# A change to a kernel

A Trainium2 kernel in raw Bass. Each change is traced through the code before it is run; then its result is given, and at the end why.

## The inputs

The reference program's inputs, by name, type and shape:

~~~text
x: float32 [16, 100, 512]
ctx_2048: float32 [16, 361, 512]
mask_Bx1xSxS2_ff0: float32 [16, 1, 100, 361]
L0_xattn_Wq: float32 [512, 512]
L0_xattn_bq: float32 [512]
L0_xattn_Wk: float32 [512, 128]
L0_xattn_bk: float32 [128]
L0_xattn_Wv: float32 [512, 128]
L0_xattn_bv: float32 [128]
L0_xattn_Wo: float32 [512, 512]
L0_xattn_bo: float32 [512]
L0_xattn_gamma: float32 [512]
L0_xattn_beta: float32 [512]
L1_xattn_w_q: float32 [512, 512]
L1_xattn_w_k: float32 [512, 512]
L1_xattn_w_v: float32 [512, 512]
L1_xattn_w_o: float32 [512, 512]
L1_xattn_alpha: float32 []
~~~

## The kernel

This version passes the check below. Parts that the changes do not touch are left out, as marked.

~~~python
from contextlib import ExitStack
import concourse.bass as bass
from concourse import mybir
F32 = mybir.dt.float32
F32R = mybir.dt.float32r
ACT = mybir.ActivationFunctionType
ALU = mybir.AluOpType
AX = mybir.AxisListType
B, L, S, H = 16, 100, 361, 512
NH, KVH, HD = 32, 8, 16
J = NH // KVH
P = 128
KT = H // P
SP2 = S + 1
SC = 3
LAST = S - 2 * P
JL = J * L
EPS = 1e-6
LOOP = (2, 14)
STEPS = (-2, B + 2)
# ... lines 21 to 28 stand in the diff
def upto(count):
    return min(count, B) if isinstance(count, int) else count
def emptied(bank, piece, i):
# ... lines 32 to 34 left out
        behind, before = divmod(at - back, len(users))
# ... lines 36 to 40 left out
def wait(eng, sem, value):
    if not (isinstance(value, int) and value <= 0):
        eng.wait_ge(sem, value)
def hold(eng, sem, value):
    wait(eng, sem, value)
    if not isinstance(value, int):
        eng.nop(nofuse=True)
def ring(b, par, dmas=1):
    return (8 * b - 8 * par + 16) * dmas
def run_steps(nc, eng, body, after=None):
# ... lines 51 to 61 left out
def build(nc, xT_d, x_d, ctxT_d, ctx_d, mask_d, maskT_d, wq_d, wk_d, wv_d, wo_d, bq_d, bk_d, bv_d,
          bo_d, gamma_d, beta_d, w1q_d, w1k_d, w1v_d, w1o_d, alpha_d, out_d):
    with ExitStack() as ctx:
        def sb(name, shape, dt=F32):
            return ctx.enter_context(nc.sbuf_tensor(name, shape, dt))
        def sem(name):
            return ctx.enter_context(nc.semaphore(name))
# ... lines 69 to 71 left out
        work = ctx.enter_context(nc.psum_tensor("work", [P, 2, 512], F32))
        wq_h, wq_l = sb("wq_h", [P, KT, H], F32R), sb("wq_l", [P, KT, H], F32R)
        wk_h, wk_l = sb("wk_h", [P, KT, P], F32R), sb("wk_l", [P, KT, P], F32R)
        wv_h, wv_l = sb("wv_h", [P, KT, P], F32R), sb("wv_l", [P, KT, P], F32R)
        m_h, m_l = sb("m_h", [P, KT, H], F32R), sb("m_l", [P, KT, H], F32R)
        n_w = sb("n_w", [P, KT, H])
        wo_w = sb("wo_w", [P, J, H])
        bq_b, gamma_b, beta_b, bo_b = (sb(n, [L, H]) for n in ("bq_b", "gamma_b", "beta_b", "bo_b"))
# ... lines 80 to 86 stand in the diff
        xT = sb("xT", [P, KT * L])
        cT = sb("cT", [P, KT * SP2])
        x_h, x_l = sb("x_h", [P, JL], F32R), sb("x_l", [P, JL], F32R)
        c_h, c_l = sb("c_h", [P, KT * SP2], F32R), sb("c_l", [P, KT * SP2], F32R)
        q_n = sb("q_n", [L, H])
        q_h, q_l = sb("q_h", [P, JL], F32R), sb("q_l", [P, JL], F32R)
        k_h, k_l = sb("k_h", [P, SP2], F32R), sb("k_l", [P, SP2], F32R)
        vT = sb("vT", [P, SP2])
        va = [sb(f"va{p}", [P, SC, KVH, 2 * HD]) for p in range(2)]
        qs = [sb(f"qs{p}", [66, KVH, JL], F32R) for p in range(2)]
        ks = [sb(f"ks{p}", [66, KVH, SC * P], F32R) for p in range(2)]
        mask_n = [sb(f"mask_n{p}", [L, S]) for p in range(2)]
# ... lines 99 to 102 left out
        pr = sb("pr", [P, 4, SC, JL])
        o_s = [sb(f"o_s{h}", [P, JL]) for h in range(2)]
        o_n, r_b = sb("o_n", [P, JL]), sb("r_b", [P, JL])
# ... lines 106 to 109 left out
        nm1, s1, ra0, ra = sb("nm1", [L, 1]), sb("s1", [L, 1]), sb("ra0", [L, 1]), sb("ra", [L, 1])
        p1, p1_t = sb("p1", [L, SP2]), sb("p1_t", [P, SC, L])
# ... lines 112 to 117 left out
        prep_act, prep_dve, prep_pool, prep_pe = sem("prep_act"), sem("prep_dve"), sem("prep_pool"), sem("prep_pe")
        x_in = sem("x_in")
        c_in = sem("c_in")
        c4_in = sem("c4_in")
        xh_ok, xl_ok, ch_ok, cl_ok = (sem(n) for n in ("xh_ok", "xl_ok", "ch_ok", "cl_ok"))
        q_mm, q_nat, q_tr, qh_ok, ql_ok = (sem(n) for n in ("q_mm", "q_nat", "q_tr", "qh_ok", "ql_ok"))
        k_mm, kh_ok, kl_ok = sem("k_mm"), sem("kh_ok"), sem("kl_ok")
        v_mm, vT_ok, v_tr, va_ok = sem("v_mm"), sem("vT_ok"), sem("v_tr"), sem("va_ok")
        k_out, q_out = sem("k_out"), sem("q_out")
# ... lines 127 to 130 left out
        m_tr, mh_ok, ml_ok = sem("m_tr"), sem("mh_ok"), sem("ml_ok")
# ... lines 132 to 137 left out
        ot_in, r_ok, on_ok = sem("ot_in"), sem("r_ok"), sem("on_ok")
        xn_in, xb_ok = sem("xn_in"), sem("xb_ok")
        y_mm, y_ok, st_ok, mv_ok, ve_ok, rstd_ok, xc_ok, xg_ok, x1_ok = (
            sem(n) for n in ("y_mm", "y_ok", "st_ok", "mv_ok", "ve_ok", "rstd_ok", "xc_ok", "xg_ok", "x1_ok"))
        x1_tr, x1h_ok, x1l_ok = sem("x1_tr"), sem("x1h_ok"), sem("x1l_ok")
        xm_mm, xm_ok, xm_tr, xmt_ok = sem("xm_mm"), sem("xm_ok"), sem("xm_tr"), sem("xmt_ok")
        s1_mm, nm_ok, p1_ok, ra0_ok, ra_ok = (sem(n) for n in ("s1_mm", "nm_ok", "p1_ok", "ra0_ok", "ra_ok"))
        p1_tr, p1t_ok, cn_in, cx_mm, cxt_ok = (sem(n) for n in ("p1_tr", "p1t_ok", "cn_in", "cx_mm", "cxt_ok"))
# ... lines 146 to 149 left out
        def _(sp):
# ... lines 151 to 158 left out
            sp.dma_start(bk_c[:, :], bk_d).then_inc(w_in[1], 16)
# ... lines 160 to 167 left out
            def step(i, par, has):
                odd = 1 - par
                def stack_in(b, p, half):
                    gs = slice(4 * half, 4 * half + 4)
                    for r in range(4):
                        sp.dma_start(ks[p][HD * r:HD * (r + 1), gs, 0:SP2].bitcast(F32),
# ... lines 174 to 178 left out
                def maxima_in(b, half, stack):
                    hold(sp, mh_ok, 2 * b + half + 1)
                    hold(sp, ml_ok, 2 * b + half + 1)
                    for row, t in ((64, mt_h[half]), (65, mt_l[half])):
# ... lines 183 to 196 stand in the diff
                    sp.dma_start(cT[:, :], ctxT_d[b, :, :]).then_inc(c_in, 16)
                if has(0):
                    maxima_in(i, 1, qs[par])
                if has(2):
                    b = i + 2
                    hold(sp, a_mx, NH * (i + 1))
                    sp.dma_start(mask_n[par][:, :], mask_d[b, :, :]).then_inc(mn_in[par], 16)
                if has(-1):
                    b = i - 1
                    hold(sp, os_ok, 2 * b + 2)
                    sp.dma_start(o_dr[odd, P:2 * P, :], o_s[1][:, :]).then_inc(os_out[1], 16)
                    hold(sp, xg_ok, b)
                    sp.dma_start(y[:, :], x_d[b, :, :]).then_inc(xn_in, 16)
# ... lines 210 to 216 stand in the diff
                if has(1):
                    hold(sp, sc_add, 16 * i)
                    hold(sp, sc_pool, 8 * i)
                    sp.dma_start(mask_t[odd][:, :, :], maskT_d[i + 1, :, :, :]).then_inc(mt_in[odd], 16)
                if has(-1):
                    b = i - 1
                    hold(sp, ch_ok, upto(i + 3))
                    hold(sp, cl_ok, upto(i + 3))
                    hold(sp, s1_mm, b)
                    sp.dma_start(cT[:, :], ctxT_d[b, :, :]).then_inc(c4_in, 16)
                    hold(sp, cx_mm, b)
                    sp.dma_start(ctx_n[:, :, :], ctx_d[b, :, :, :]).then_inc(cn_in, 16)
                if has(-2):
                    b = i - 2
                    hold(sp, res_ok, b + 1)
# ... lines 232 to 238 left out
                if has(2):
# ... lines 240 to 243 left out
                    sp.dma_start(q_dr[par, 0, :, :], q_h[:, :].bitcast(F32)).then_inc(q_out, 16)
                    sp.dma_start(q_dr[par, 1, :, :], q_l[:, :].bitcast(F32)).then_inc(q_out, 16)
                    hold(sp, kh_ok, b + 1)
                    hold(sp, kl_ok, b + 1)
                    sp.dma_start(k_dr[par, 0, :, :], k_h[:, :].bitcast(F32)).then_inc(k_out, 16)
                    sp.dma_start(k_dr[par, 1, :, :], k_l[:, :].bitcast(F32)).then_inc(k_out, 16)
# ... lines 250 to 257 left out
        def _(pe):
            bank_read = dict(p1t_ok=p1t_ok, cxt_ok=cxt_ok, res_ok=res_ok, ml_ok=ml_ok, va_ok=va_ok, x1l_ok=x1l_ok,
                             xmt_ok=xmt_ok, p1_ok=p1_ok, q_nat=q_nat, kl_ok=kl_ok, ql_ok=ql_ok, vT_ok=vT_ok,
# ... lines 261 to 263 left out
            pe.wait_ge(prep_dve, 4)
            pe.wait_ge(prep_pool, 9)
            for j in range(J):
                nc.tensor.matmul(o_ps[0:L, :], bv_b[:, :], wo_w[:, j, :], start=(j == 0), stop=False)
            nc.tensor.matmul(o_ps[0:L, :], ones[0:1, :], bo_r[:, :], start=False, stop=True).then_inc(prep_pe, 1)
            def after(i):
                n = i - STEPS[0]
                pe.wait_ge(w_in[2 + n], 32)
# ... lines 272 to 281 stand in the diff
                                              start=(o == 0), stop=(o == KT - 1))
                    mm.then_inc(prep_pe, 1)
                if n == 1:
# ... lines 285 to 289 left out
            def step(i, par, has):
                odd = 1 - par
                def bank(w, piece):
                    name, count = emptied(w, piece, i)
                    wait(pe, bank_read.get(name), count)
                    return work[:, w, :]
                def scores(g):
# ... lines 297 to 310 left out
                def heads(n0, n1):
                    if not has(1):
                        return
                    b = i + 1
                    for n in range(n0, n1):
                        g, j = n // J, n % J
                        if n % (NH // 2) == 0:
                            pe.wait_ge(st_in[n // (NH // 2)], 128 * (b + 1))
                        wait(pe, a_mx, NH * b + n - 1)
                        nc.tensor.matmul(mx_ps[0:L, n % 2, 0:SP2], qs[odd][0:64, g, L * j:L * (j + 1)],
                                         ks[odd][0:64, g, 0:SP2], start=True, stop=True).then_inc(a_mm, 1)
                def values(off, half):
                    if not has(off):
                        return
                    b, p = i + off, (par + off) % 2
                    pe.wait_ge(ex_ok, 8 * b + 4 * half + 4)
                    if half == 0:
                        pe.wait_ge(va_ok, 2 * (b + 1))
                    wait(pe, os_ok, 2 * b + half)
                    for c in range(SC):
                        k = P if c < 2 else LAST
                        for q in range(4):
                            mm = nc.tensor.matmul(o_ps[32 * q:32 * (q + 1), 0:JL], va[p][0:k, c, 4 * half + q, :],
                                                  pr[0:k, q, c, :], start=(c == 0), stop=(c == SC - 1))
                    mm.then_inc(pv_mm, 1)
                def turn_maxima(off, half, w, piece):
                    if not has(off):
                        return
                    b, p = i + off, (par + off) % 2
                    pe.wait_ge(a_mx, NH * b + 16 * (half + 1))
                    dst = bank(w, piece)
                    nc.tensor.matmul(dst[0:16, 0:L], mx[p][:, 16 * half:16 * half + 16], ident[0:L, 0:L],
                                     is_transpose=True, start=True, stop=True).then_inc(m_tr, 1)
                def turn4(w, piece, src, done):
                    dst = bank(w, piece)
                    for j in range(KT):
                        mm = nc.tensor.matmul(dst[:, L * j:L * (j + 1)], src(j), ident[0:L, 0:L],
                                              is_transpose=True, start=True, stop=True)
                    mm.then_inc(done, 1)
                def q_part(k0, k1):
                    if not has(2):
                        return
                    if k0 == 0:
                        pe.wait_ge(xh_ok, i + 3)
                        pe.wait_ge(xl_ok, i + 3)
                        bank(1, "q")
                    for k in range(k0, k1):
                        xs = slice(L * k, L * (k + 1))
                        mm = product(work[0:L, 1, :], x_h[:, xs], x_l[:, xs], wq_h[:, k, :], wq_l[:, k, :], k, KT - 1)
                    if k1 == KT:
                        mm.then_inc(q_mm, 1)
                def ctx_part(piece, w_h, w_l, k0, k1, done):
                    if not has(2):
                        return
                    if k0 == 0:
                        pe.wait_ge(ch_ok, i + 3)
                        pe.wait_ge(cl_ok, i + 3)
                        bank(1, piece)
                    for k in range(k0, k1):
                        cs = slice(SP2 * k, SP2 * (k + 1))
                        mm = product(work[:, 1, 0:SP2], w_h[:, k, :], w_l[:, k, :], c_h[:, cs], c_l[:, cs], k, KT - 1)
                    if k1 == KT:
                        mm.then_inc(done, 1)
                def cx_part(t0, t1):
                    if not has(-2):
                        return
                    if t0 == 0:
                        pe.wait_ge(p1t_ok, 2 * (i - 1))
                        pe.wait_ge(cn_in, 16 * (i - 1))
                        bank(0, "cx")
                    for t in range(t0, t1):
                        for c in range(SC):
                            k = P if c < 2 else LAST
                            mm = nc.tensor.matmul(work[:, 0, L * t:L * (t + 1)], ctx_n[0:k, c, P * t:P * (t + 1)],
                                                  p1_t[0:k, c, :], start=(c == 0), stop=(c == SC - 1))
                    if t1 == KT:
                        mm.then_inc(cx_mm, 1)
                def d_part(k0, k1):
                    if not has(-2):
                        return
                    if k0 == 0:
                        pe.wait_ge(cxt_ok, i - 1)
                        bank(0, "d")
                    for k in range(k0, k1):
                        mm = nc.tensor.matmul(work[0:L, 0, :], turned[:, L * k:L * (k + 1)], n_w[:, k, :],
                                              start=(k == 0), stop=(k == KT - 1))
                    if k1 == KT:
                        mm.then_inc(d_mm, 1)
                def y_part(j0, j1):
# ... lines 400 to 408 stand in the diff
                        mm.then_inc(y_mm, 1)
                def xm_part(k0, k1):
                    if not has(-1):
                        return
                    if k0 == 0:
                        pe.wait_ge(x1h_ok, i)
                        pe.wait_ge(x1l_ok, i)
                        bank(0, "xm")
                    for k in range(k0, k1):
                        xs = slice(L * k, L * (k + 1))
                        mm = product(work[0:L, 0, :], x_h[:, xs], x_l[:, xs], m_h[:, k, :], m_l[:, k, :], k, KT - 1)
                    if k1 == KT:
                        mm.then_inc(xm_mm, 1)
                def s1_part(k0, k1):
                    if not has(-1):
                        return
                    if k0 == 0:
                        pe.wait_ge(xmt_ok, i)
                        pe.wait_ge(c4_in, 16 * i)
                        bank(0, "s1")
                    for k in range(k0, k1):
                        mm = nc.tensor.matmul(work[0:L, 0, 0:SP2], turned[:, L * k:L * (k + 1)],
# ... lines 431 to 442 stand in the diff
                        k = P if c < 2 else LAST
# ... lines 444 to 450 stand in the diff
                        k = P if c < 2 else LAST
# ... lines 452 to 517 stand in the diff
        def _(dve):
            st = pr[:, :, :, :].rearrange("p a b c -> p (a b c)")
            V = nc.vector
            dve.wait_ge(prep_act, 1)
            V.tensor_tensor(wq_l[:, :, :].rearrange("p a b -> p (a b)"), st[:, 0:2048],
                            wq_h[:, :, :].rearrange("p a b -> p (a b)").bitcast(F32), ALU.subtract).then_inc(prep_dve, 1)
            dve.wait_ge(prep_act, 2)
            V.tensor_tensor(wk_l[:, :, :].rearrange("p a b -> p (a b)"), st[:, 2048:2560],
                            wk_h[:, :, :].rearrange("p a b -> p (a b)").bitcast(F32), ALU.subtract).then_inc(prep_dve, 1)
            dve.wait_ge(prep_act, 3)
            V.tensor_tensor(wv_l[:, :, :].rearrange("p a b -> p (a b)"), st[:, 2560:3072],
                            wv_h[:, :, :].rearrange("p a b -> p (a b)").bitcast(F32), ALU.subtract).then_inc(prep_dve, 1)
            dve.wait_ge(w_in[1], 128)
# ... lines 531 to 537 stand in the diff
                if i == STEPS[0]:
                    for t in range(KT):
                        dve.wait_ge(prep_act, 3 + t + 1)
                        src = sc_ps[:, t, :] if t < SC else o_ps[:, :]
                        V.scalar_tensor_tensor(m_l[:, t, :], src, float(H) ** -0.5, m_h[:, t, :].bitcast(F32),
                                               ALU.mult, ALU.subtract).then_inc(prep_dve, 1)
            def step(i, par, has):
                odd = 1 - par
                def add_mask(g):
# ... lines 547 to 555 left out
                    for c in range(2):
                        dve.wait_ge(sc_mm, 24 * b + 3 * g + c + 1)
                        V.tensor_tensor(pr[:, g % 4, c, :].rearrange("p (j l) -> p j l", j=J),
                                        sc_ps[:, c, 0:JL].rearrange("p (j l) -> p j l", j=J),
                                        mask_t[par][:, c, :].unsqueeze(1).to_broadcast([P, J, L]),
                                        ALU.add).then_inc(sc_add, 1)
                def maxima(n0, n1):
                    if not has(1):
                        return
                    b = i + 1
                    if n0 == 0:
                        dve.wait_ge(mn_in[odd], ring(b, odd))
                        wait(dve, m_tr, 2 * (b - 1))
                    for n in range(n0, n1):
                        hold(dve, a_mm, NH * b + n + 1)
                        src = mx_ps[0:L, n % 2, 0:S]
                        V.tensor_tensor_reduce(out=src, in0=src, in1=mask_n[odd][:, :], scale=1.0, scalar=-3.0e38,
                                               op0=ALU.add, op1=ALU.max,
                                               accum_out=mx[odd][:, n:n + 1]).then_inc(a_mx, 1)
                def maxima_low(b, half, w):
                    dve.wait_ge(mh_ok, 2 * b + half + 1)
# ... lines 577 to 583 stand in the diff
                    wait(dve, p1_ok, b)
                    V.tensor_reduce(nm1[:, :], work[0:L, 0, 0:S], AX.X, ALU.max, negate=True).then_inc(nm_ok, 1)
                maxima(0, 2)
                if has(0):
                    maxima_low(i, 1, 1)
                if has(2):
                    b = i + 2
                    dve.wait_ge(xh_ok, b + 1)
# ... lines 592 to 597 stand in the diff
                    dve.wait_ge(p1_ok, b + 1)
                    wait(dve, ra_ok, b)
                    V.reciprocal(ra0[:, :], s1[:, :]).then_inc(ra0_ok, 1)
                    dve.wait_ge(ra0_ok, b + 1)
                    wait(dve, res_ok, b)
# ... lines 603 to 629 stand in the diff
                    dve.wait_ge(xb_ok, b + 1)
                    V.tensor_tensor(y[:, :], work[0:L, 0, :], y[:, :], ALU.add).then_inc(y_ok, 1)
                    dve.wait_ge(y_ok, b + 1)
                    V.bn_stats(stats[:, :], y[:, :]).then_inc(st_ok, 1)
# ... lines 634 to 675 stand in the diff
            st = pr[:, :, :, :].rearrange("p a b c -> p (a b c)")
            A = nc.scalar
            act.wait_ge(w_in[0], 48)
            A.activation(wq_h[:, :, :].rearrange("p a b -> p (a b)"), st[:, 0:2048], ACT.Copy).then_inc(prep_act, 1)
            A.activation(wk_h[:, :, :].rearrange("p a b -> p (a b)"), st[:, 2048:2560], ACT.Copy).then_inc(prep_act, 1)
            A.activation(wv_h[:, :, :].rearrange("p a b -> p (a b)"), st[:, 2560:3072], ACT.Copy).then_inc(prep_act, 1)
            act.wait_ge(prep_act, 3)
            act.wait_ge(prep_dve, 3)
            act.dma_start(st[:, 0:2048], w1q_d).then_inc(w_in[2], 16)
            act.dma_start(st[:, 2048:4096], w1k_d).then_inc(w_in[2], 16)
            def after(i):
                n = i - STEPS[0]
                for t in range(KT):
                    act.wait_ge(prep_pe, 1 + KT * n + t + 1)
                    src = sc_ps[:, t, :] if t < SC else o_ps[:, :]
                    if n == 0:
                        A.activation(m_h[:, t, :], src, ACT.Copy, scale=float(H) ** -0.5).then_inc(prep_act, 1)
                    else:
                        A.activation(n_w[:, t, :], src, ACT.Copy).then_inc(prep_act, 1)
            def step(i, par, has):
                odd = 1 - par
                def copy_scores(g):
                    if not has(0):
                        return
                    b = i
                    act.wait_ge(sc_mm, 24 * b + 3 * g + 3)
                    if g == 0:
                        wait(act, pv_mm, 2 * b)
                    if g == 4:
                        act.wait_ge(pv_mm, 2 * b + 1)
                    A.activation(pr[:, g % 4, 2, :], sc_ps[:, 2, 0:JL], ACT.Copy).then_inc(sc_cp, 1)
                def probabilities(g):
                    if not has(0):
                        return
                    b = i
                    act.wait_ge(sc_add, 2 * (8 * b + g + 1))
                    act.wait_ge(sc_pool, 8 * b + g + 1)
                    t = pr[:, g % 4, :, :].rearrange("p c n -> p (c n)")
                    A.activation(t, t, ACT.Exp).then_inc(ex_ok, 1)
                def output(off, half):
                    if not has(off):
                        return
                    b = i + off
                    act.wait_ge(pv_mm, 2 * b + half + 1)
                    wait(act, os_out[half], 16 * b)
                    A.activation(o_s[half][:, :], o_ps[:, 0:JL], ACT.Copy).then_inc(os_ok, 1)
                def maxima_high(b, half, w):
# ... lines 723 to 761 stand in the diff
                    wait(act, pv_mm, 2 * (b - 1))
                    for c0, c1, k in ((0, 2, P), (2, 3, LAST)):
# ... lines 764 to 799 stand in the diff
                    act.wait_ge(q_mm, upto(i + 3))
# ... lines 801 to 820 stand in the diff
                    wait(act, s1_mm, b)
                    wait(act, d_mm, b)
                    A.activation(turned[:, :], work[:, 0, 0:JL], ACT.Copy).then_inc(xmt_ok, 1)
                probabilities(7)
            run_steps(nc, act, step, after)
        @block.gpsimd
        def _(pool):
            G = nc.gpsimd
# ... lines 829 to 833 left out
            for p in range(2):
                pool.wait_ge(prep_pool, 3 + 3 * p)
                pool.memset(ks[p][0:64, :, SP2:SC * P].bitcast(F32), 0.0).then_inc(prep_pool, 1)
# ... lines 837 to 841 left out
            def step(i, par, has):
                odd = 1 - par
                def add_mask(g):
                    if not has(0):
                        return
                    b = i
                    if g == 0:
                        pool.wait_ge(mt_in[par], ring(b, par))
                    pool.wait_ge(sc_cp, 8 * b + g + 1)
                    t = pr[:, g % 4, 2, :].rearrange("p (j l) -> p j l", j=J)
# ... lines 852 to 868 stand in the diff
                    b = i - 1
                    pool.wait_ge(mv_ok, b + 1)
                    hold(pool, rstd_ok, b)
                    G.tensor_scalar(ve[:, :], mv[:, 1:2], EPS, None, ALU.add).then_inc(ve_ok, 1)
# ... lines 873 to 886 stand in the diff
def kernel(**inputs):
    import numpy as np
# ... lines 889 to 893 left out
    def by_head(w):
        return w.reshape(-1, KVH, J, HD).transpose(0, 2, 1, 3).reshape(-1, H)
# ... lines 896 to 899 left out
    cT = np.pad(c.transpose(0, 2, 1), ((0, 0), (0, 0), (0, SP2 - S)))
    arrays = {
        "xT": chunks(x.transpose(0, 2, 1), P, KT).reshape(B, P, -1),
# ... lines 903 to 932 left out
~~~

## The check

Each version is built for the chip and then run in the instruction-level simulator with its race detector on. The run must end, and the outputs must be finite and agree with the reference within bounds. A version can fail by a data race, a semaphore race, a deadlock, NaN or inf, wrong values, a read of memory that it has not written, or a refusal by the build. The simulator fills memory that was never written with NaN and refuses most reads of bytes that still belong to an earlier tile.

## Change 1, to the kernel above

~~~diff
--- before.py
+++ after.py
@@ -21,8 +21,8 @@
 BANK_USERS = (
     (("p1t", -2, "p1t_ok", 2, 2), ("cx", -2, "cxt_ok", 1, 1), ("d", -2, "res_ok", 1, 1), ("y", -1, "y_ok", 1, 1),
      ("x1t", -1, "x1l_ok", 1, 1), ("xm", -1, "xm_ok", 1, 1), ("xmt", -1, "xmt_ok", 1, 1), ("s1", -1, "p1_ok", 1, 1)),
-    (("c1", 0, "ml_ok", 2, 2), ("vt", 1, "va_ok", 2, 2), ("q", 2, "q_nat", 1, 1), ("c0", 1, "ml_ok", 2, 1),
-     ("qt", 2, "ql_ok", 1, 1), ("k", 2, "kl_ok", 1, 1), ("v", 2, "vT_ok", 1, 1)),
+    (("vt", 1, "va_ok", 2, 2), ("c1", 0, "ml_ok", 2, 2), ("q", 2, "q_nat", 1, 1), ("qt", 2, "ql_ok", 1, 1),
+     ("k", 2, "kl_ok", 1, 1), ("c0", 1, "ml_ok", 2, 1), ("v", 2, "vT_ok", 1, 1)),
 )
 def in_range(batch):
     return 0 <= batch < B
@@ -80,7 +80,7 @@
         bk_c, bv_c = sb("bk_c", [P, 1]), sb("bv_c", [P, 1])
         bo_r = sb("bo_r", [1, H])
         alpha_c = sb("alpha_c", [L, 1])
-        half_c, minus_c = sb("half_c", [L, 1]), sb("minus_c", [P, 1])
+        half_c = sb("half_c", [L, 1])
         ident = sb("ident", [P, P])
         ones = sb("ones", [P, L])
         bv_b = sb("bv_b", [P, L])
@@ -183,14 +183,16 @@
                         dst = stack[row:row + 1, 4 * half:4 * half + 4, :].bitcast(F32).rearrange(
                             "p g (j l) -> p (g j) l", j=J)
                         sp.dma_start(dst, t[:, :].bitcast(F32)).then_inc(m_in[half], 16)
+                if has(2):
+                    b = i + 2
+                    hold(sp, xh_ok, b)
+                    hold(sp, xl_ok, b)
+                    sp.dma_start(xT[:, :], xT_d[b, :, :]).then_inc(x_in, 16)
                 if has(1):
                     hold(sp, sc_mm, 24 * i)
                     stack_in(i + 1, odd, 1)
                 if has(2):
                     b = i + 2
-                    hold(sp, xh_ok, b)
-                    hold(sp, xl_ok, b)
-                    sp.dma_start(xT[:, :], xT_d[b, :, :]).then_inc(x_in, 16)
                     hold(sp, ch_ok, b)
                     hold(sp, cl_ok, b)
                     hold(sp, s1_mm, i - 1)
@@ -210,7 +212,7 @@
                     hold(sp, os_out[0], 16 * (b + 1))
                     hold(sp, os_out[1], 16 * (b + 1))
                     hold(sp, y_mm, b)
-                    hold(sp, on_ok, b)
+                    hold(sp, on_ok, J * b)
                     rows = o_dr[odd, :, :].rearrange("(g r) c -> g r c", r=2 * HD)
                     sp.dma_start(r_b[:, :], rows[:, HD:2 * HD, :]).then_inc(ot_in, 16)
                     sp.dma_start(o_n[:, :], rows[:, 0:HD, :]).then_inc(ot_in, 16)
@@ -272,10 +274,10 @@
                 for t in range(KT):
                     dst = sc_ps[:, t, :] if t < SC else o_ps[:, :]
                     if n == 0 and t == SC:
-                        pe.wait_ge(prep_dve, 7)
+                        pe.wait_ge(prep_dve, 6)
                     if n == 1:
                         pe.wait_ge(prep_act, 3 + t + 1)
-                        pe.wait_ge(prep_dve, 7 + t + 1)
+                        pe.wait_ge(prep_dve, 6 + t + 1)
                     for o in range(KT):
                         mm = nc.tensor.matmul(dst, st[:, 512 * o + P * t:512 * o + P * (t + 1)],
                                               st[:, 2048 + 512 * o:2048 + 512 * (o + 1)],
@@ -400,9 +402,9 @@
                     if not has(-1):
                         return
                     if j0 == 0:
-                        pe.wait_ge(on_ok, i)
                         bank(0, "y")
                     for j in range(j0, j1):
+                        pe.wait_ge(on_ok, J * (i - 1) + j + 1)
                         mm = nc.tensor.matmul(work[0:L, 0, :], o_n[:, L * j:L * (j + 1)], wo_w[:, j, :],
                                               start=(j == 0), stop=(j == J - 1))
                     if j1 == J:
@@ -431,12 +433,9 @@
                                               cT[:, SP2 * k:SP2 * (k + 1)], start=(k == 0), stop=(k == KT - 1))
                     if k1 == KT:
                         mm.then_inc(s1_mm, 1)
-                scores(0)
-                heads(0, 2)
-                turn_maxima(0, 1, 1, "c1")
-                values(-1, 1)
-                heads(2, 4)
-                if has(-2):
+                def turn_p1():
+                    if not has(-2):
+                        return
                     pe.wait_ge(p1_ok, i - 1)
                     bank(0, "p1t")
                     for c in range(SC):
@@ -444,7 +443,9 @@
                         mm = nc.tensor.matmul(work[0:k, 0, L * c:L * (c + 1)], p1[:, P * c:P * c + k], ident[0:L, 0:L],
                                               is_transpose=True, start=True, stop=True)
                     mm.then_inc(p1_tr, 1)
-                if has(1):
+                def turn_v():
+                    if not has(1):
+                        return
                     pe.wait_ge(vT_ok, i + 2)
                     bank(1, "vt")
                     for c in range(SC):
@@ -452,66 +453,79 @@
                         mm = nc.tensor.matmul(work[0:k, 1, P * c:P * (c + 1)], vT[:, P * c:P * c + k], ident[:, :],
                                               is_transpose=True, start=True, stop=True)
                     mm.then_inc(v_tr, 1)
+                scores(0)
+                turn_v()
+                heads(0, 2)
+                turn_maxima(0, 1, 1, "c1")
+                values(-1, 1)
+                heads(2, 4)
+                turn_p1()
+                q_part(0, 1)
                 scores(1)
                 heads(4, 5)
-                q_part(0, 1)
+                q_part(1, 3)
                 heads(5, 6)
+                q_part(3, 4)
+                heads(6, 7)
                 cx_part(0, 2)
-                heads(6, 7)
-                cx_part(2, 4)
                 heads(7, 8)
-                q_part(1, 2)
+                cx_part(2, 3)
                 scores(2)
                 heads(8, 9)
-                q_part(2, 4)
+                cx_part(3, 4)
                 heads(9, 10)
-                d_part(0, 1)
+                d_part(0, 2)
                 heads(10, 11)
-                d_part(1, 3)
+                if has(2):
+                    pe.wait_ge(q_nat, i + 3)
+                    turn4(1, "qt", lambda j: q_n[:, P * j:P * (j + 1)], q_tr)
+                d_part(2, 3)
                 heads(11, 12)
                 d_part(3, 4)
                 scores(3)
                 heads(12, 13)
+                ctx_part("k", wk_h, wk_l, 0, 2, k_mm)
+                heads(13, 14)
+                ctx_part("k", wk_h, wk_l, 2, 4, k_mm)
+                heads(14, 15)
                 y_part(0, 1)
-                heads(13, 14)
+                heads(15, 16)
                 y_part(1, 2)
-                heads(14, 15)
+                scores(4)
+                heads(16, 17)
                 y_part(2, 3)
-                heads(15, 16)
+                heads(17, 18)
                 y_part(3, 4)
-                scores(4)
-                heads(16, 18)
                 turn_maxima(1, 0, 1, "c0")
+                heads(18, 19)
                 values(0, 0)
-                heads(18, 20)
-                if has(2):
-                    pe.wait_ge(q_nat, i + 3)
-                    turn4(1, "qt", lambda j: q_n[:, P * j:P * (j + 1)], q_tr)
+                heads(19, 20)
                 scores(5)
-                heads(20, 22)
-                ctx_part("k", wk_h, wk_l, 0, 2, k_mm)
-                heads(22, 23)
-                ctx_part("k", wk_h, wk_l, 2, 4, k_mm)
-                heads(23, 24)
+                heads(20, 21)
+                ctx_part("v", wv_h, wv_l, 0, 1, v_mm)
+                heads(21, 22)
+                ctx_part("v", wv_h, wv_l, 1, 2, v_mm)
+                heads(22, 24)
+                scores(6)
+                heads(24, 25)
                 if has(-1):
                     pe.wait_ge(x1_ok, i)
                     turn4(0, "x1t", lambda j: x1[odd][:, P * j:P * (j + 1)], x1_tr)
-                scores(6)
-                heads(24, 26)
+                heads(25, 26)
+                ctx_part("v", wv_h, wv_l, 2, 4, v_mm)
+                heads(26, 27)
                 xm_part(0, 2)
-                heads(26, 27)
-                xm_part(2, 4)
                 heads(27, 28)
-                ctx_part("v", wv_h, wv_l, 0, 2, v_mm)
+                xm_part(2, 3)
                 scores(7)
                 heads(28, 29)
-                ctx_part("v", wv_h, wv_l, 2, 4, v_mm)
+                xm_part(3, 4)
+                heads(29, 30)
                 if has(-1):
                     pe.wait_ge(xm_ok, i)
                     turn4(0, "xmt", lambda j: xm_n[:, P * j:P * (j + 1)], xm_tr)
-                heads(29, 31)
+                heads(30, 32)
                 s1_part(0, 2)
-                heads(31, 32)
                 s1_part(2, 4)
             run_steps(nc, pe, step, after)
         @block.vector
@@ -531,7 +545,6 @@
             dve.wait_ge(prep_pool, 1)
             V.tensor_scalar(bv_b[:, :], ones[:, :], bv_c[:, 0:1], None, ALU.mult).then_inc(prep_dve, 1)
             V.memset(half_c[:, :], -0.5).then_inc(prep_dve, 1)
-            V.memset(minus_c[:, :], -1.0).then_inc(prep_dve, 1)
             dve.wait_ge(prep_pe, 1)
             V.tensor_copy(bo_b[:, :], o_ps[0:L, :]).then_inc(prep_dve, 1)
             def after(i):
@@ -577,7 +590,15 @@
                     wait(dve, m_in[half], 32 * b)
                     V.scalar_tensor_tensor(mt_l[half][:, :], work[0:16, w, 0:L], -1.0, mt_h[half][:, :].bitcast(F32),
                                            ALU.mult, ALU.subtract).then_inc(ml_ok, 1)
-                add_mask(0)
+                def normalise(j):
+                    if not has(-1):
+                        return
+                    b, cols = i - 1, slice(L * j, L * (j + 1))
+                    if j == 0:
+                        dve.wait_ge(ot_in, 32 * (b + 1))
+                    V.reciprocal(r_b[:, cols], r_b[:, cols]).then_inc(r_ok, 1)
+                    dve.wait_ge(r_ok, J * b + j + 1)
+                    V.tensor_tensor(o_n[:, cols], o_n[:, cols], r_b[:, cols], ALU.mult).then_inc(on_ok, 1)
                 if has(-2):
                     b = i - 2
                     dve.wait_ge(s1_mm, b + 1)
@@ -592,6 +613,7 @@
                     wait(dve, q_mm, b)
                     wait(dve, xm_mm, i - 1)
                     V.tensor_tensor(x_l[:, :], xT[:, :], x_h[:, :].bitcast(F32), ALU.subtract).then_inc(xl_ok, 1)
+                add_mask(0)
                 maxima(2, 4)
                 if has(-2):
                     b = i - 2
@@ -603,27 +625,42 @@
                     V.tensor_scalar(ra[:, :], ra0[:, :], alpha_c[:, 0:1], None, ALU.mult).then_inc(ra_ok, 1)
                 add_mask(1)
                 maxima(4, 8)
-                add_mask(2)
-                maxima(8, 9)
                 if has(2):
                     b = i + 2
                     dve.wait_ge(q_mm, b + 1)
                     wait(dve, q_tr, b)
                     V.tensor_tensor(q_n[:, :], work[0:L, 1, :], bq_b[:, :], ALU.add).then_inc(q_nat, 1)
-                maxima(9, 12)
-                if has(-1):
-                    dve.wait_ge(ot_in, 32 * i)
-                    V.reciprocal(r_b[:, :], r_b[:, :]).then_inc(r_ok, 1)
-                    dve.wait_ge(r_ok, i)
-                    V.tensor_tensor(o_n[:, :], o_n[:, :], r_b[:, :], ALU.mult).then_inc(on_ok, 1)
+                add_mask(2)
+                maxima(8, 9)
+                normalise(0)
+                maxima(9, 10)
+                normalise(1)
+                maxima(10, 11)
+                if has(2):
+                    b = i + 2
+                    dve.wait_ge(qh_ok, b + 1)
+                    wait(dve, q_out, 32 * b)
+                    V.scalar_tensor_tensor(q_l[:, :], work[:, 1, 0:JL], 0.25, q_h[:, :].bitcast(F32),
+                                           ALU.mult, ALU.subtract).then_inc(ql_ok, 1)
+                normalise(2)
+                maxima(11, 12)
+                normalise(3)
+                add_mask(3)
                 if has(-2):
                     b = i - 2
                     dve.wait_ge(d_mm, b + 1)
                     dve.wait_ge(ra_ok, b + 1)
                     V.scalar_tensor_tensor(x1[par][:, :], work[0:L, 0, :], ra[:, 0:1], x1[par][:, :],
                                            ALU.mult, ALU.add).then_inc(res_ok, 1)
-                add_mask(3)
-                maxima(12, 16)
+                maxima(12, 14)
+                if has(2):
+                    b = i + 2
+                    dve.wait_ge(kh_ok, b + 1)
+                    wait(dve, k_out, 32 * b)
+                    V.scalar_tensor_tensor(k_l[:, :], work[:, 1, 0:SP2], bk_c[:, 0:1], k_h[:, :].bitcast(F32),
+                                           ALU.add, ALU.subtract).then_inc(kl_ok, 1)
+                maxima(14, 16)
+                maxima(16, 18)
                 if has(-1):
                     b = i - 1
                     dve.wait_ge(y_mm, b + 1)
@@ -634,42 +671,29 @@
                     dve.wait_ge(st_ok, b + 1)
                     hold(dve, ve_ok, b)
                     V.bn_aggr(mv[:, :], stats[:, :]).then_inc(mv_ok, 1)
-                maxima(16, 18)
                 if has(1):
                     maxima_low(i + 1, 0, 1)
+                maxima(18, 19)
                 if has(-1):
                     b = i - 1
                     dve.wait_ge(rstd_ok, b + 1)
                     dve.wait_ge(mv_ok, b + 1)
                     V.tensor_scalar(y[:, :], y[:, :], mv[:, 0:1], rstd[:, 0:1], ALU.subtract, ALU.mult).then_inc(xc_ok, 1)
-                maxima(18, 20)
                 add_mask(4)
-                if has(2):
-                    b = i + 2
-                    dve.wait_ge(qh_ok, b + 1)
-                    wait(dve, q_out, 32 * b)
-                    V.scalar_tensor_tensor(q_l[:, :], work[:, 1, 0:JL], 0.25, q_h[:, :].bitcast(F32),
-                                           ALU.mult, ALU.subtract).then_inc(ql_ok, 1)
-                maxima(20, 22)
+                maxima(19, 20)
                 add_mask(5)
-                maxima(22, 24)
-                if has(2):
-                    b = i + 2
-                    dve.wait_ge(kh_ok, b + 1)
-                    wait(dve, k_out, 32 * b)
-                    V.scalar_tensor_tensor(k_l[:, :], work[:, 1, 0:SP2], bk_c[:, 0:1], k_h[:, :].bitcast(F32),
-                                           ALU.add, ALU.subtract).then_inc(kl_ok, 1)
+                maxima(20, 24)
+                add_mask(6)
+                maxima(24, 25)
                 if has(-1):
                     b = i - 1
                     dve.wait_ge(x1h_ok, b + 1)
                     wait(dve, xm_mm, b)
                     dve.wait_ge(q_mm, upto(i + 3))
                     V.tensor_tensor(x_l[:, :], work[:, 0, 0:JL], x_h[:, :].bitcast(F32), ALU.subtract).then_inc(x1l_ok, 1)
-                maxima(24, 26)
-                add_mask(6)
-                maxima(26, 29)
+                maxima(25, 28)
                 add_mask(7)
-                maxima(29, 32)
+                maxima(28, 32)
             run_steps(nc, dve, step, after)
         @block.scalar
         def _(act):
@@ -723,39 +747,6 @@
                     act.wait_ge(m_tr, 2 * b + half + 1)
                     wait(act, m_in[half], 32 * b)
                     A.activation(mt_h[half][:, :], work[0:16, w, 0:L], ACT.Copy, scale=-1.0).then_inc(mh_ok, 1)
-                copy_scores(0)
-                if has(-2):
-                    b = i - 2
-                    act.wait_ge(nm_ok, b + 1)
-                    wait(act, p1_tr, b)
-                    wait(act, ra0_ok, b)
-                    A.activation(p1[:, 0:S], work[0:L, 0, 0:S], ACT.Exp, bias=nm1[:, 0:1],
-                                 accum_out=s1[:, :]).then_inc(p1_ok, 1)
-                if has(0):
-                    maxima_high(i, 1, 1)
-                if has(2):
-                    b = i + 2
-                    act.wait_ge(x_in, 16 * (b + 1))
-                    wait(act, q_mm, b)
-                    wait(act, xl_ok, b)
-                    wait(act, xm_mm, i - 1)
-                    wait(act, x1l_ok, i - 1)
-                    A.activation(x_h[:, :], xT[:, :], ACT.Copy).then_inc(xh_ok, 1)
-                output(-1, 1)
-                if has(2):
-                    b = i + 2
-                    act.wait_ge(c_in, 16 * (b + 1))
-                    wait(act, v_mm, b)
-                    wait(act, cl_ok, b)
-                    A.activation(c_h[:, :], cT[:, :], ACT.Copy).then_inc(ch_ok, 1)
-                if has(-2):
-                    b = i - 2
-                    act.wait_ge(p1_tr, b + 1)
-                    wait(act, cx_mm, b)
-                    A.activation(p1_t[:, 0:2, :].rearrange("p c l -> p (c l)"), work[:, 0, 0:2 * L],
-                                 ACT.Copy).then_inc(p1t_ok, 1)
-                    A.activation(p1_t[0:LAST, 2, :], work[0:LAST, 0, 2 * L:3 * L], ACT.Copy).then_inc(p1t_ok, 1)
-                probabilities(0)
                 if has(1):
                     b = i + 1
                     act.wait_ge(v_tr, b + 1)
@@ -764,36 +755,70 @@
                         A.activation(va[odd][0:k, c0:c1, :, 0:HD].rearrange("p c g d -> p (c g) d"),
                                      work[0:k, 1, P * c0:P * c1].rearrange("p (n d) -> p n d", d=HD),
                                      ACT.Copy).then_inc(va_ok, 1)
+                if has(-2):
+                    b = i - 2
+                    act.wait_ge(nm_ok, b + 1)
+                    wait(act, p1_tr, b)
+                    wait(act, ra0_ok, b)
+                    A.activation(p1[:, 0:S], work[0:L, 0, 0:S], ACT.Exp, bias=nm1[:, 0:1],
+                                 accum_out=s1[:, :]).then_inc(p1_ok, 1)
+                if has(2):
+                    b = i + 2
+                    act.wait_ge(x_in, 16 * (b + 1))
+                    wait(act, q_mm, b)
+                    wait(act, xl_ok, b)
+                    wait(act, xm_mm, i - 1)
+                    wait(act, x1l_ok, i - 1)
+                    A.activation(x_h[:, :], xT[:, :], ACT.Copy).then_inc(xh_ok, 1)
+                if has(0):
+                    maxima_high(i, 1, 1)
+                output(-1, 1)
+                copy_scores(0)
+                if has(-2):
+                    b = i - 2
+                    act.wait_ge(p1_tr, b + 1)
+                    wait(act, cx_mm, b)
+                    A.activation(p1_t[:, 0:2, :].rearrange("p c l -> p (c l)"), work[:, 0, 0:2 * L],
+                                 ACT.Copy).then_inc(p1t_ok, 1)
+                    A.activation(p1_t[0:LAST, 2, :], work[0:LAST, 0, 2 * L:3 * L], ACT.Copy).then_inc(p1t_ok, 1)
+                if has(2):
+                    b = i + 2
+                    act.wait_ge(c_in, 16 * (b + 1))
+                    wait(act, v_mm, b)
+                    wait(act, cl_ok, b)
+                    A.activation(c_h[:, :], cT[:, :], ACT.Copy).then_inc(ch_ok, 1)
+                probabilities(0)
                 copy_scores(1)
+                probabilities(1)
                 if has(-2):
                     b = i - 2
                     act.wait_ge(cx_mm, b + 1)
                     wait(act, d_mm, b)
                     act.wait_ge(s1_mm, b + 1)
                     A.activation(turned[:, :], work[:, 0, 0:JL], ACT.Copy).then_inc(cxt_ok, 1)
-                probabilities(1)
                 copy_scores(2)
-                probabilities(2)
-                copy_scores(3)
-                probabilities(3)
-                copy_scores(4)
-                if has(1):
-                    maxima_high(i + 1, 0, 1)
-                output(0, 0)
                 if has(2):
                     b = i + 2
                     act.wait_ge(q_tr, b + 1)
                     wait(act, q_out, 32 * b)
                     wait(act, ql_ok, b)
                     A.activation(q_h[:, :], work[:, 1, 0:JL], ACT.Copy, scale=0.25).then_inc(qh_ok, 1)
-                probabilities(4)
-                copy_scores(5)
+                probabilities(2)
+                copy_scores(3)
                 if has(2):
                     b = i + 2
                     act.wait_ge(k_mm, b + 1)
                     wait(act, k_out, 32 * b)
                     wait(act, kl_ok, b)
                     A.activation(k_h[:, :], work[:, 1, 0:SP2], ACT.Identity, bias=bk_c[:, 0:1]).then_inc(kh_ok, 1)
+                probabilities(3)
+                if has(1):
+                    maxima_high(i + 1, 0, 1)
+                output(0, 0)
+                copy_scores(4)
+                probabilities(4)
+                copy_scores(5)
+                probabilities(5)
                 if has(-1):
                     b = i - 1
                     act.wait_ge(x1_tr, b + 1)
@@ -801,20 +826,19 @@
                     act.wait_ge(xl_ok, upto(i + 3))
                     wait(act, xm_mm, b)
                     A.activation(x_h[:, :], work[:, 0, 0:JL], ACT.Copy).then_inc(x1h_ok, 1)
-                probabilities(5)
                 copy_scores(6)
+                if has(2):
+                    b = i + 2
+                    act.wait_ge(v_mm, b + 1)
+                    wait(act, v_tr, b)
+                    A.activation(vT[:, :], work[:, 1, 0:SP2], ACT.Copy).then_inc(vT_ok, 1)
+                probabilities(6)
                 if has(-1):
                     b = i - 1
                     act.wait_ge(xm_mm, b + 1)
                     wait(act, xm_tr, b)
                     A.activation(xm_n[:, :], work[0:L, 0, :], ACT.Copy).then_inc(xm_ok, 1)
-                probabilities(6)
                 copy_scores(7)
-                if has(2):
-                    b = i + 2
-                    act.wait_ge(v_mm, b + 1)
-                    wait(act, v_tr, b)
-                    A.activation(vT[:, :], work[:, 1, 0:SP2], ACT.Copy).then_inc(vT_ok, 1)
                 if has(-1):
                     b = i - 1
                     act.wait_ge(xm_tr, b + 1)
@@ -852,17 +876,17 @@
                     G.tensor_tensor(t, t, mask_t[par][:, 2, :].unsqueeze(1).to_broadcast([P, J, L]),
                                     ALU.add).then_inc(sc_pool, 1)
                 add_mask(0)
-                if has(-1):
-                    b = i - 1
-                    pool.wait_ge(xn_in, 16 * (b + 1))
-                    pool.wait_ge(prep_dve, 7)
-                    G.tensor_tensor(y[:, :], y[:, :], bo_b[:, :], ALU.add).then_inc(xb_ok, 1)
                 if has(2):
                     b = i + 2
                     pool.wait_ge(ch_ok, b + 1)
                     wait(pool, v_mm, b)
                     G.tensor_tensor(c_l[:, :], cT[:, :], c_h[:, :].bitcast(F32), ALU.subtract).then_inc(cl_ok, 1)
                 add_mask(1)
+                if has(-1):
+                    b = i - 1
+                    pool.wait_ge(xn_in, 16 * (b + 1))
+                    pool.wait_ge(prep_dve, 6)
+                    G.tensor_tensor(y[:, :], y[:, :], bo_b[:, :], ALU.add).then_inc(xb_ok, 1)
                 add_mask(2)
                 add_mask(3)
                 if has(-1):
@@ -873,14 +897,18 @@
                     pool.wait_ge(ve_ok, b + 1)
                     wait(pool, xc_ok, b)
                     G.tensor_tensor(rstd[:, :], ve[:, :], half_c[:, :], ALU.pow).then_inc(rstd_ok, 1)
+                add_mask(4)
+                if has(-1):
+                    b = i - 1
                     pool.wait_ge(xc_ok, b + 1)
                     if not isinstance(b, int) or b >= 2:
                         pool.wait_ge(out_ok[odd], ring(b - 2, odd))
                     G.tensor_tensor(x1[odd][:, :], y[:, :], gamma_b[:, :], ALU.mult).then_inc(xg_ok, 1)
                     pool.wait_ge(xg_ok, b + 1)
                     G.tensor_tensor(x1[odd][:, :], x1[odd][:, :], beta_b[:, :], ALU.add).then_inc(x1_ok, 1)
-                for g in range(4, KVH):
-                    add_mask(g)
+                add_mask(5)
+                add_mask(6)
+                add_mask(7)
             run_steps(nc, pool, step)
 _INS = ("xT", "x", "ctxT", "ctx", "mask", "maskT", "wq", "wk", "wv", "wo", "bq", "bk", "bv", "bo",
         "gamma", "beta", "w1q", "w1k", "w1v", "w1o", "alpha")
~~~

### Trace

1. Hunks in order.
 - BANK_USERS bank 1 is reordered: from c1, vt, q, c0, qt, k, v to vt, c1, q, qt, k, c0, v.
 - `minus_c` is dropped.
 - SP loads xT before `stack_in(i + 1, odd, 1)`.
 - SP holds `on_ok` at `J * b`.
 - PE prep waits on `prep_dve` go from 7 to 6.
 - `y_part` waits `on_ok` per chunk.
 - `turn_p1` and `turn_v` become functions, and the PE step order is rewritten.
 - The DVE memset of `minus_c` goes.
 - DVE gains `normalise(j)`, and its step order is rewritten.
 - ACT's step order is rewritten, with the `va` copy now first.
 - Pool moves `c_l`, the `bo_b` add and `xg`/`x1`, and waits `prep_dve` 6.

2. Prep counts. The `prep_dve` increments are wq_l 1, wk_l 2, wv_l 3, bv_b 4, half_c 5, bo_b 6, then m_l for t = 0..3 giving 7..10. PE waits 4 for `bv_b`, which matches. PE waits 6 before it overwrites `o_ps`, which matches the `V.tensor_copy(bo_b...)`. The `6 + t + 1` waits match m_l, and Pool's 6 matches bo_b. No printed line still reads `minus_c`; unprinted lines are not judged. The arithmetic is consistent.

3. Chunked normalisation. For batch b, `normalise` raises `on_ok` to 4b+1..4b+4, and `r_ok` likewise. `y_part` at step i (batch i-1) waits `J * (i - 1) + j + 1`. At i=1 that is 1, 2, 3, 4. SP's hold before it reloads `r_b` and `o_n` is `J * b`, which is 0 for b=0 and 4 for b=1, all chunks of the previous batch; `hold(sp, y_mm, b)` also covers the matmul reads of `o_n`. Each chunk multiplies only after its own `r_ok`. This one holds.

4. PE order against the bank lists. On bank 1 PE issues vt (`turn_v`), c1, q, qt, k, c0, v, the same as the new tuple. On bank 0 it issues p1t, cx, d, y, x1t, xm, xmt, s1, the same as the unchanged tuple. So the accumulating pieces of one bank do not interleave with another user of that bank.

5. What does moving `vt` before `c1` make `c1` wait for? `turn_maxima(0, 1, 1, "c1")` calls `bank(w, piece)`, which is `name, count = emptied(w, piece, i)` followed by `wait(pe, bank_read.get(name), count)`. Part of `emptied` is left out, but the printed line `divmod(at - back, len(users))` walks back through the tuple. For "c1", at=1 and back=1, so the result is index 0 in the same step: `("vt", 1, "va_ok", 2, 2)`. The user vt at step i serves batch i+1, so the wait is for `va_ok` to reach 2(i+1)+2. At i=1 that is 6. The wait is also needed in substance, since ACT reads `work[0:k, 1, ...]` in the va copy and c1 writes that same bank.

6. Who raises `va_ok` to 6? ACT's va block, with b = i+1 = 2, makes two activations, over `(0, 2, P), (2, 3, LAST)`, each with `.then_inc(va_ok, 1)`. Batches 0 and 1 gave 4 in steps -1 and 0, so step 1 must give 5 and 6. Before those activations the block has `act.wait_ge(v_tr, b + 1)` and the unchanged line `wait(act, pv_mm, 2 * (b - 1))`. For b=2 the second is `pv_mm` >= 2. The wait protects `va[odd]`, which still holds batch i-1 = 0 for its value matmuls.

7. Who raises `pv_mm` to 2? `values` ends with `mm.then_inc(pv_mm, 1)`, once per half. Batch 0 half 0 is `values(0, 0)` at step 0, giving 1. Batch 0 half 1 is `values(-1, 1)` at step 1, giving 2. No other printed line increments it.

8. Where does that stand on PE? The new order is `scores(0)`, `turn_v()`, `heads(0, 2)`, `turn_maxima(0, 1, 1, "c1")`, `values(-1, 1)`. The c1 wait is on PE's own instruction stream, ahead of `values(-1, 1)`. So at i=1:
 - PE at c1 waits for `va_ok` 6;
 - ACT at the va copy waits for `pv_mm` 2;
 - `pv_mm` 2 comes from PE's `values(-1, 1)`, behind c1.

 This is a cycle. The TensorE reordering that the Trainium skill describes only pulls LDWEIGHTS ahead, and matmuls start and complete in program order, so `values` cannot pass c1.

9. Could the cycle open on some schedule? In step 1, `has(1)` holds for batch 2, `has(0)` for batch 1 and `has(-1)` for batch 0, with B=16, so all three blocks are emitted. The `a_mx` wait in `turn_maxima` is met by step 0's maxima and does not matter. The before order escaped because c1 looked back to `v` (`vT_ok`), with `values(-1, 1)` ahead of vt. ACT's place for the va copy is not the only cause: c1 depends on `va_ok` wherever that copy stands, and the copy depends on a later PE instruction.

10. Do earlier steps survive? At i=-2, `turn_v` and c1 both return by `has`. At i=-1, vt for batch 0 runs and c1 returns; the va wait value is 2*(0-1) = -2, which `wait` skips. At i=0, b=1 gives value 0, skipped, so `va_ok` reaches 4 and c1 at i=0 asks for 2*1+2 = 4, which is met. The first stuck step is i=1, before the loop part at 2.

11. Remaining places, briefly.
 - q: `q_nat` on DVE follows maxima 4..7. PE reaches head 7 after q finishes and `cx_part(0, 2)`, and cx needs ACT's `p1t_ok`, which stands after `copy_scores(0)`. No cycle.
 - qt and k: `q_l` after maxima 10 matches `qt` after head 10. `k_l` after maxima 13 needs the k product, which ends before head 14. No cycle.
 - `add_mask(4)` on DVE follows maxima 18, and PE issues head 18 before `values(0, 0)`. Its own waits are left out; nothing printed blocks it.
 - `rstd` on Pool needs `mv_ok`, which DVE raises before its `rstd_ok` wait. No cycle.
 - x_h: ACT waits `xm_mm` i-1 and `x1l_ok` i-1, both from the previous step, and SP's earlier xT load waits only on x_h and x_l of the previous batch. No hazard.

12. Weighing. The one fault found is certain on every schedule: at step 1, PE and ACT wait on each other through `va_ok` and `pv_mm`. No printed line shows a race or a wrong operand earlier than that. The forecast is that the run stops in a deadlock at i=1, before any output is complete.

Verdict before the run: it deadlocks (chance of passing: 3 in 100).

### Result

The version deadlocked.

~~~text
DeadlockException: Deadlock detected!
simulate(): machine quiescent with 10 timeline(s) still parked — deadlock:
  Core 0: ACT waits for PE, PE waits for ACT.
  The program has branches, so an instruction said to be still to come may never run.
  Core 0: ACT is stuck at I-4151 (Activation, kernel.py:755): pv_mm (Sem148) is 1 and must be >= 2. PE I-1113 (Matmult, kernel.py:335) would add 1, but comes 13 instructions after I-1099, where PE is stuck; 10 more instructions would add to it.
  Core 0: PE is stuck at I-1099 (Matmult, kernel.py:344): va_ok (Sem127) is 4 and must be >= 6. ACT I-4151 (Activation, kernel.py:755) would add 1, but ACT is stuck at it; 7 more instructions would add to it.
  Core 0: SP is stuck at I-188 (EventSemaphore, just before kernel.py:185): mh_ok (Sem139) is 3 and must be >= 4. ACT I-4159 (Activation, kernel.py:749) would add 1, but comes 5 instructions after I-4151, where ACT is stuck; 8 more instructions would add to it.
  Core 0: PL is stuck at I-4844 (TensorTensor, kernel.py:876): sc_cp (Sem145) is 8 and must be >= 9. ACT I-4164 (Activation, kernel.py:730) would add 1, but comes 8 instructions after I-4151, where ACT is stuck; 39 more instructions would add to it.
  Co
~~~

## Trying a fix

Steps 5 to 8 found it: PE stands at the `c1` wait for `va_ok` 6 (value 4), ACT at `pv_mm` 2 (value 1), which `values(-1, 1)` supplies 13 PE instructions later. Issuing `values(-1, 1)` before `c1` keeps the new `vt` order and every wait.

~~~diff
--- before.py
+++ after.py
@@ -457,6 +457,6 @@
                 turn_v()
                 heads(0, 2)
+                values(-1, 1)
                 turn_maxima(0, 1, 1, "c1")
-                values(-1, 1)
                 heads(2, 4)
                 turn_p1()
~~~

At step i, `values(-1, 1)` needs only `ex_ok` 8i and `os_ok` 2i - 1 from step i-1, plus `va_ok` already reached. It brings `pv_mm` to 2i, ACT brings `va_ok` to 2i + 4, and `c1` proceeds. Bank order and counts stay as they are. The risk is a second fault further on in the four rewritten orders, resting partly on left-out waits; the printed ones show no other cycle. Chance of passing: 86 in 100.

The patched version passed the check.

The run confirms that the swap cures the deadlock with every wait kept; the patched version was not run on a chip. The patch gives up c1's place ahead of `values(-1, 1)`. The forecast says openly that it rests partly on left-out waits. No other printed place needs mending.

## Why change 1 failed

The rule that decides the case is that a wait in an engine's queue must not need, directly or through the waits of other engines, an increment that stands behind it in that queue. It comes from the code's waits and from the Trainium skill's page on PSUM: ScalarE's queue is strict FIFO and matmuls keep program order.

Before the change `values(-1, 1)` preceded vt, and c1 did not look back to it. A chip would hang too (not run); the skill's page "Debugging Trainium Hangs" lists unsatisfiable waits as a cause.

The trace in hindsight. Steps 5 to 8 decided it, and the values that they recount agree with the message. Step 1 lists `c_l` among the lines that Pool moves; the diff leaves it between `add_mask(0)` and `add_mask(1)` and moves the `bo_b` add past it, which does not touch the fault. Step 9 rightly says that moving the ACT copy alone would not free c1.

Step 11 says of DVE's `add_mask(4)`: "Its own waits are left out". That holds for some lines only. The wait `dve.wait_ge(sc_mm, 24 * b + 3 * g + c + 1)` is printed; for g=4 it asks 24b+13 and 24b+14, and PE issues `scores(4)` before head 16, so nothing follows from the slip.

Step 5 leaned on the left-out part of `emptied`, and the message settles it. The patched version passes with the new `BANK_USERS` order and the new ACT order kept, so the rest of the change, `normalise` included, holds under the check.

To carry over. When a rotation of users of one PSUM bank is reordered, recompute which semaphore each user now waits for, and check that its increment does not depend on an instruction later in the waiting engine's own queue.
